# A change to a kernel

A Trainium2 kernel in raw Bass. Each change is traced through the code before it is run; then its result is given, and at the end why.

## The inputs

From the reference program:

~~~python
kernel_name = 'mk_gnn_preln_d4_gnn_r32_779d95'
~~~

The reference program's inputs, by name, type and shape:

~~~text
x: float32 [50000, 64]
src: int32 [50000]
dst: int32 [50000]
edge_attr_3: float32 [50000, 3]
L0_gnn_W: float32 [64, 64]
L0_gnn_b: float32 [64]
L0_gnn_prelu_a: float32 [1]
L1_gnn_weight: float32 [64, 64]
L1_gnn_bias: float32 [64]
L2_gnn_We1: float32 [129, 64]
L2_gnn_be1: float32 [64]
L2_gnn_We2: float32 [64, 64]
L2_gnn_be2: float32 [64]
L2_gnn_Wa: float32 [64, 1]
L2_gnn_ba: float32 [1]
L2_gnn_Wn1: float32 [128, 64]
L2_gnn_bn1: float32 [64]
L2_gnn_Wn2: float32 [64, 64]
L2_gnn_bn2: float32 [64]
L3_gnn_W: float32 [64, 64]
L3_gnn_b: float32 [64]
~~~

## The kernel

This version passes the check below.

~~~python
from contextlib import ExitStack
import concourse.bass as bass
from concourse import mybir
F32 = mybir.dt.float32
F16 = mybir.dt.float16
I32 = mybir.dt.int32
ALU = mybir.AluOpType
ACT = mybir.ActivationFunctionType
AX = mybir.AxisListType
P = 128
N = 50000
E = 50000
D = 64
C = 392
FULL = N // C
REST = N - FULL * C
ROWS = P * C
DUMP = ROWS
EPS = 1e-5
PAIRS = C // 2
RING = 7
CHUNK = 14
CHUNKS = C // CHUNK
CW = CHUNK * D
NRING = 4
ZW = CW // 2
W2 = 2 * D
L0, L1, L2, L3 = range(4)
def wait(eng, sem, value):
    if not (isinstance(value, int) and value <= 0):
        eng.wait_ge(sem, value)
def pipeline(eng, steps, ring, stages):
    for s in range(ring):
        for lag, stage in stages:
            if s >= lag:
                stage(s - lag, s - lag, 0)
    with eng.Fori(1, steps // ring) as i:
        for s in range(ring):
            for lag, stage in stages:
                stage(i * ring + (s - lag), (s - lag) % ring, i + (s - lag) // ring)
    for s in range(max(lag for lag, _ in stages)):
        for lag, stage in stages:
            if s < lag:
                stage(steps + s - lag, (s - lag) % ring, steps // ring + (s - lag) // ring)
def linker(eng, sem, before):
    count = [before]
    def link(ins):
        count[0] = count[0] + 1
        ins.then_inc(sem, 1)
        eng.wait_ge(sem, count[0])
    return link
def gnn_kernel(nc, x, src, dst, edge_attr, W0, b0, prelu_a, W1, b1, We1, be1, We2, be2, Wa, ba,
               Wn1, bn1, Wn2, bn2, W3, b3, out):
    table = [nc.dram_tensor(f"table{l}", [ROWS, D], F32, kind="Internal").ap() for l in range(4)]
    acc = [[nc.dram_tensor(f"acc{l}_{k}", [ROWS + P, D], F32, kind="Internal").ap() for k in range(2)]
           for l in range(4)]
    def by_partition(t):
        return t[0:ROWS, :].rearrange("(p t) d -> p (t d)", p=P)
    with ExitStack() as ctx:
        def sb(name, shape, dt=F32):
            return ctx.enter_context(nc.sbuf_tensor(name, shape, dt))
        def sem(name):
            return ctx.enter_context(nc.semaphore(name))
        xr = sb("x_resident", [P, C * D])
        index = [sb("dst_index", [P, C], I32), sb("src_index", [P, C], I32)]
        meta = [sb(f"meta{k}", [P, C, 4]) for k in range(2)]
        target = sb("target", [P, C], I32)
        dinv = [sb(f"dinv{k}", [P, C]) for k in range(2)]
        rdeg = sb("rdeg", [P, C])
        radial = sb("radial", [P, C])
        colf = sb("colf", [P, P])
        col16 = sb("col16", [P, C], F16)
        pcol = sb("pcol", [P, 1])
        dumprow = sb("dumprow", [P, 1])
        tri = sb("tri", [P, P])
        zero = sb("zero", [P, ZW])
        expo = sb("exponent", [P, 1])
        ext = sb("ident_wa", [P, P + 2])
        ident = ext[:, 0:P]
        mats = ("W0", "W1", "W3", "We1s", "We1d", "We2", "Wn1h", "Wn1a", "Wn2")
        bd = {n: sb(f"bd_{n}", [P, P]) for n in mats}
        wrad = sb("w_radial", [P, D])
        bias = [sb(f"bias{l}", [P, D]) for l in range(4)]
        be1c, be2c, bn1c, bac, alpha, nalpha = (sb(n, [P, 1]) for n in
                                                ("be1c", "be2c", "bn1c", "bac", "alpha", "nalpha"))
        ARENA = 18 * CW + 8 * CHUNK
        arena = sb("arena", [P, ARENA])
        used = [0]
        def part(n):
            used[0] += n
            assert used[0] <= ARENA, used[0]
            return arena[:, used[0] - n:used[0]]
        e_int = [part(4).bitcast(I32) for _ in range(RING)]
        e_sct = [part(2).bitcast(I32) for _ in range(RING)]
        e_flt = [part(8) for _ in range(RING)]
        e_meta = [part(8) for _ in range(RING)]
        e_rank = [part(2) for _ in range(RING)]
        e_att = [part(2) for _ in range(RING)]
        e_row = [[part(W2) for _ in range(RING)] for _ in range(2)]
        e_msg = [part(W2) for _ in range(RING)]
        e_eq = [part(2 * P) for _ in range(RING)]
        e_raw = [part(W2) for _ in range(RING)]
        e_T = [part(2 * P) for _ in range(2)]
        e_X = [part(W2) for _ in range(RING)]
        e_sig1 = [part(P) for _ in range(2)]
        e_sig2 = [part(P) for _ in range(2)]
        e_h1 = [part(P) for _ in range(2)]
        e_h2 = [part(P) for _ in range(2)]
        hot = [part(P + C).bitcast(F16) for _ in range(2)]
        junk = [[part(P) for _ in range(2)] for _ in range(2)]
        edge_used = used[0]
        attr = part(3 * C)
        tmp = [part(C) for _ in range(4)]
        tmpi = part(C).bitcast(I32)
        used[0] = 0
        n_a = [[part(CW) for _ in range(2)] for _ in range(2)]
        n_b = part(CW)
        n_T, n_y, n_r, n_h = ([part(CW) for _ in range(2)] for _ in range(4))
        n_q = [part(CW) for _ in range(NRING)]
        n_s = part(CW)
        n_m, n_v = ([part(CHUNK) for _ in range(NRING)] for _ in range(2))
        psum = ctx.enter_context(nc.psum_tensor("psum", [P, 8, 512], F32))
        p_hist = psum[:, 0, 0:C]
        p_key = [psum[:, 1 + k, :] for k in range(2)]
        p_sum = [psum[:, 3 + k, 0:W2] for k in range(2)]
        p_T = psum[:, 5, 0:2 * P]
        p_mlp = [psum[:, 6, 0:P], psum[:, 7, 0:P]]
        p_nat = psum[:, 0, 0:P + 2]
        flat = psum[:, :, :].rearrange("p b c -> p (b c)")
        p_nT = [flat[:, 2048 * 0 + 1024 * k:1024 * k + CW] for k in range(2)]
        p_nO = [flat[:, 2048 + 1024 * k:2048 + 1024 * k + CW] for k in range(2)]
        x_loaded, edges_loaded, weights_loaded = sem("x_loaded"), sem("edges_loaded"), sem("weights_loaded")
        pad_clear, iota_done, setup_step, setup_pow = (sem(n) for n in
                                                       ("pad_clear", "iota_done", "setup_step", "setup_pow"))
        zero_ready, zeroed = sem("zero_ready"), sem("zeroed")
        flipped, flip_copied = sem("flipped"), sem("flip_copied")
        squares = sem("attr_squares")
        meta_ready, onehot, counted = sem("meta_ready"), sem("onehot"), sem("counted")
        ranked, distance, target_made, target_kept = (sem(n) for n in
                                                      ("ranked", "distance", "target_made", "target_kept"))
        rows_ready = sem("rows_ready")
        gathered = [sem(f"gathered{s}") for s in range(RING)]
        key_spread, equal, summed, msg_ready = (sem(n) for n in ("key_spread", "equal", "summed", "msg_ready"))
        added = [sem(f"added{k}") for k in range(2)]
        flipped_rows, rows_T, radial_term = sem("flipped_rows"), sem("rows_T"), sem("radial_term")
        mlp1, sig1, act1, mlp2, sig2, act2 = (sem(n) for n in ("mlp1", "sig1", "act1", "mlp2", "sig2", "act2"))
        natural, att_ready, weighted = sem("natural"), sem("att_ready"), sem("weighted")
        loaded = [sem(f"loaded{k}") for k in range(NRING)]
        agg_T, agg_T_kept, agg_out = sem("agg_T"), sem("agg_T_kept"), sem("agg_out")
        z_out, z_sig, z_ready = sem("z_out"), sem("z_sig"), sem("z_ready")
        o_read, biased, rectified, x_new = sem("o_read"), sem("biased"), sem("rectified"), sem("x_new")
        x_part, x_sum, var_sum, norm_step, mean_ready = (sem(n) for n in
                                                         ("x_part", "x_sum", "var_sum", "norm_step", "mean_ready"))
        centred, squared, var_ready, rstd_ready, h_ready = (sem(n) for n in
                                                            ("centred", "squared", "var_ready", "rstd_ready", "h_ready"))
        stored = [sem(f"stored{k}") for k in range(NRING)]
        out_stored = sem("out_stored")
        sources = [[], [acc[0][0], acc[0][1]], [acc[1][0], acc[1][1]], [acc[2][0], acc[2][1], table[2]],
                   [acc[3][0], acc[3][1]]]
        targets = [[table[0], acc[0][0]], [table[1], acc[1][0]], [table[2]], [table[3]]]
        HALF = CHUNKS // NRING
        loads_before = [16 * HALF * sum(len(s) for s in sources[:n]) for n in range(6)]
        stores_before = [16 * HALF * sum(len(t) for t in targets[:n]) for n in range(5)]
        counts_plus, hist_closed = sem("counts_plus"), sem("hist_closed")
        wait_over, wait_over_v = sem("wait_over"), sem("wait_over_v")
        meta_built, weights_clear = sem("meta_built"), sem("weights_clear")
        parts = ((0, 96), (96, 112), (112, FULL))
        def filled(a, w):
            return a[0:FULL * C, :].rearrange("(p t) d -> p (t d)", t=C)
        def rest(a):
            return a[FULL * C:N, :].rearrange("(p t) d -> p (t d)", p=1)
        def bias_of(n):
            return bias[n - 1][:, :].unsqueeze(1).to_broadcast([P, CHUNK, D])
        def pair(t, j):
            return t[:, j * W2:(j + 1) * W2]
        def cols(c):
            return bass.ds(c * CHUNK, CHUNK)
        def spread(t, n):
            return t.unsqueeze(2).to_broadcast([P, n, D])
        def grid(t, n=CHUNK):
            return t.rearrange("p (t d) -> p t d", d=D) if len(t.shape) == 2 else t
        def x_of(c):
            return xr[:, bass.ds(c * CW, CW)]
        def last_use(q, slot):
            return q if slot == 0 else q - 1
        def key_of(l):
            return 1 if l == L2 else 0
        tables_in = [1, 1, 2, 1]
        gathers_before = [16 * 2 * (PAIRS // RING) * sum(tables_in[:l]) for l in range(4)]
        Z_FIRST = C * D // ZW
        ZERO0 = 16 * (Z_FIRST + 3)
        ZERO_ALL = ZERO0 + 16 * 5 * (Z_FIRST + 1)
        EDGE_LOADS = 16 * 4 * 3
        WEIGHT_LOADS = 16 * (2 * len(mats) + 2 + 1 + 4 + 6 + 2)
        block = ctx.enter_context(nc.Block())
        @block.sync
        def _(sp):
            src2, dst2 = (a.rearrange("(n o) -> n o", o=1) for a in (src, dst))
            todo = [(attr, edge_attr, 3), (index[0], dst2, 1), (index[1], src2, 1)]
            for tile, a, w in todo:
                sp.dma_start(tile[0:96, :], filled(a, w)[0:96, :]).then_inc(edges_loaded, 16)
            sp.dma_start(xr[0:96, :], filled(x, D)[0:96, :]).then_inc(x_loaded, 16)
            sp.wait_ge(pad_clear, 1)
            for tile, a, w in todo:
                for lo, hi in parts[1:]:
                    sp.dma_start(tile[lo:hi, :], filled(a, w)[lo:hi, :]).then_inc(edges_loaded, 16)
                sp.dma_start(tile[FULL:P, 0:REST * w], rest(a)).then_inc(edges_loaded, 16)
            for lo, hi in parts[1:]:
                sp.dma_start(xr[lo:hi, :], filled(x, D)[lo:hi, :]).then_inc(x_loaded, 16)
            sp.dma_start(xr[FULL:P, 0:REST * D], rest(x)).then_inc(x_loaded, 16)
            def clear(a):
                with sp.Fori(0, Z_FIRST) as i:
                    sp.dma_start(by_partition(a)[:, bass.ds(i * ZW, ZW)], zero[:, :]).then_inc(zeroed, 16)
            def clear_spare(a):
                sp.dma_start(a[DUMP:DUMP + P, :], zero[:, 0:D]).then_inc(zeroed, 16)
            sp.wait_ge(zero_ready, 1)
            clear(acc[0][1])
            for a in (acc[0][0], acc[0][1], acc[1][0]):
                clear_spare(a)
            for n in range(5):
                if n == 1:
                    for a in (acc[1][1], acc[2][0], acc[2][1], acc[3][0], acc[3][1]):
                        clear(a)
                        clear_spare(a)
                    sp.wait_ge(counts_plus, 2)
                    sp.wait_ge(target_kept, PAIRS)
                if n:
                    for k in range(2):
                        sp.wait_ge(added[k], 16 * PAIRS * n)
                def load(c, slot, turn, n=n):
                    wait(sp, agg_T, (n - 1) * CHUNKS + c - (0 if n == 3 else 1))
                    for buf, a in zip((n_a[0][slot % 2], n_a[1][slot % 2], n_b), sources[n]):
                        sp.dma_start(buf, by_partition(a)[:, bass.ds(c * CW, CW)]).then_inc(loaded[slot], 16)
                def store(c, slot, turn, n=n):
                    sp.wait_ge(h_ready, n * CHUNKS + c + 1)
                    for a in targets[n]:
                        sp.dma_start(by_partition(a)[:, bass.ds(c * CW, CW)],
                                     n_h[slot % 2]).then_inc(stored[slot], 16)
                def store_out(c, slot, turn):
                    sp.wait_ge(x_new, 3 * CHUNKS + c + 1)
                    for lo, hi in ((0, 112), (112, FULL)):
                        sp.dma_start(filled(out, D)[lo:hi, bass.ds(c * CW, CW)],
                                     xr[lo:hi, bass.ds(c * CW, CW)]).then_inc(out_stored, 16)
                stages = [(0, load)] if n else []
                stages.append((4, store if n < 4 else store_out))
                pipeline(sp, CHUNKS, NRING, stages)
            sp.dma_start(rest(out), xr[FULL:P, 0:REST * D]).then_inc(out_stored, 16)
            sp.wait_ge(out_stored, 16 * (2 * CHUNKS + 1))
        @block.gpsimd
        def _(pool):
            nc.gpsimd.iota(tmpi, [[1, C]], base=0, channel_multiplier=0).then_inc(iota_done, 1)
            pool.wait_ge(setup_step, 1)
            nc.gpsimd.iota(tmpi, [[1, C]], base=0, channel_multiplier=C).then_inc(iota_done, 1)
            nc.gpsimd.iota(e_int[0][:, 0:1], [[0, 1]], base=0, channel_multiplier=1)
            nc.gpsimd.iota(e_int[0][:, 1:2], [[0, 1]], base=DUMP, channel_multiplier=1)
            nc.gpsimd.memset(expo[:, :], -0.5).then_inc(iota_done, 1)
            def power(t, k):
                pool.wait_ge(counts_plus, k + 1)
                nc.gpsimd.tensor_tensor(t[:, :], t[:, :], expo[:, 0:1].to_broadcast([P, C]),
                                        ALU.pow).then_inc(setup_pow, 1)
            power(dinv[0], 0)
            for n in range(5):
                def add_bias(c, slot, turn, n=n):
                    pool.wait_ge(o_read, (n - 1) * CHUNKS + c + 1)
                    nc.gpsimd.tensor_tensor(grid(n_y[slot % 2]), grid(n_y[slot % 2]), bias_of(n),
                                            ALU.add).then_inc(biased, 1)
                def centre(c, slot, turn, n=n):
                    pool.wait_ge(mean_ready, n * CHUNKS + c + 1)
                    nc.gpsimd.tensor_tensor(grid(n_q[slot]), grid(x_of(c)), spread(n_m[slot], CHUNK),
                                            ALU.subtract).then_inc(centred, 1)
                def rstd(c, slot, turn):
                    pool.wait_ge(var_ready, 3 * CHUNKS + c + 1)
                    nc.gpsimd.tensor_tensor(n_v[slot], n_v[slot], expo[:, 0:1].to_broadcast([P, CHUNK]),
                                            ALU.pow).then_inc(rstd_ready, 1)
                pipeline(pool, CHUNKS, NRING, {0: [(0, centre)], 1: [(0, add_bias), (1, centre)],
                                               2: [(0, add_bias), (1, centre)], 3: [(0, centre), (1, rstd)],
                                               4: [(0, add_bias)]}[n])
                if n < 4:
                    l = n
                    def gather(q, slot, turn, l=l):
                        pool.wait_ge(rows_ready, l * PAIRS + q + 1)
                        pool.sem_inc(wait_over, 1)
                        for k in range(tables_in[l]):
                            for j in range(2):
                                nc.gpsimd.indirect_dma_start(
                                    out=e_row[k][slot][:, j * D:(j + 1) * D], out_offset=None, in_=table[l][:, :],
                                    in_offset=bass.IndirectOffsetOnAxis(
                                        ap=e_int[slot][:, 2 * k + j:2 * k + j + 1], axis=0),
                                ).then_inc(gathered[slot], 16)
                    def add(q, slot, turn, l=l):
                        pool.wait_ge(msg_ready, l * PAIRS + q + 1)
                        if l in (L0, L2):
                            pool.wait_ge(target_made, key_of(l) * PAIRS + q + 1)
                        for j in range(2):
                            wait(pool, added[j], 16 * (l * PAIRS + q))
                            pool.sem_inc(wait_over, 1)
                            nc.gpsimd.indirect_dma_start(
                                out=acc[l][j][:, :],
                                out_offset=bass.IndirectOffsetOnAxis(ap=e_sct[slot][:, j:j + 1], axis=0),
                                in_=e_msg[slot][:, j * D:(j + 1) * D], in_offset=None,
                                compute_op=ALU.add).then_inc(added[j], 16)
                    pool.wait_ge(zeroed, ZERO0 if l == 0 else ZERO_ALL)
                    pipeline(pool, PAIRS, RING, [(0, gather), (4 if l == L2 else 3, add)])
                    if l == 0:
                        power(dinv[1], 1)
        @block.scalar
        def _(act):
            def load(dst_, src_):
                act.dma_start(dst_, src_).then_inc(weights_loaded, 16)
            act.wait_ge(weights_clear, 1)
            blocks = {"W0": W0, "W1": W1, "W3": W3, "We1s": We1[0:D, :], "We1d": We1[D:2 * D, :], "We2": We2,
                      "Wn1h": Wn1[D - D:D, :], "Wn1a": Wn1[D:2 * D, :], "Wn2": Wn2}
            for name in mats:
                for h in range(2):
                    load(bd[name][h * D:(h + 1) * D, h * D:(h + 1) * D], blocks[name])
            for h in range(2):
                load(ext[h * D:(h + 1) * D, P + h:P + h + 1], Wa)
            load(wrad[:, :], We1[2 * D:2 * D + 1, :].to_broadcast([P, D]))
            for l, b in enumerate((b0, b1, bn2, b3)):
                load(bias[l][:, :], b.rearrange("(o d) -> o d", o=1).to_broadcast([P, D]))
            for t, b in ((be1c, be1), (be2c, be2), (bn1c, bn1)):
                for h in range(2):
                    load(t[h * D:(h + 1) * D, :], b.rearrange("(d o) -> d o", o=1))
            for t, b in ((bac, ba), (alpha, prelu_a)):
                load(t[:, :], b.rearrange("(o d) -> o d", o=1).to_broadcast([P, 1]))
            act.wait_ge(edges_loaded, EDGE_LOADS)
            nc.scalar.activation(attr, attr, ACT.Square).then_inc(squares, 1)
            def index_load(k):
                def stage(q, slot, turn):
                    wait(act, counted, k * PAIRS + q - RING + 1)
                    nc.scalar.copy(e_meta[slot].rearrange("p (a b) -> p a b", b=4),
                                   meta[k][:, bass.ds(2 * q, 2), :]).then_inc(meta_ready, 1)
                return stage
            act.wait_ge(meta_built, 1)
            pipeline(act, PAIRS, RING, [(0, index_load(0))])
            for n in range(5):
                def keep_T(c, slot, turn, n=n):
                    g = (n - 1) * CHUNKS + c
                    act.wait_ge(agg_T, g + 1)
                    wait(act, agg_out, g - 1)
                    last = nc.scalar.copy(n_T[slot % 2], p_nT[0 if n == 3 else slot % 2])
                    if n == 3:
                        last = nc.scalar.copy(n_y[slot % 2], p_nT[1])
                    last.then_inc(agg_T_kept, 1)
                def rectify(c, slot, turn):
                    act.wait_ge(biased, c + 1)
                    nc.scalar.activation(n_r[slot % 2], n_y[slot % 2], ACT.Relu, scale=-1.0)
                    nc.scalar.activation(n_y[slot % 2], n_y[slot % 2], ACT.Relu).then_inc(rectified, 1)
                def z_sigmoid(c, slot, turn):
                    act.wait_ge(z_out, c + 1)
                    nc.scalar.activation(n_r[slot % 2], p_nO[0], ACT.Sigmoid, bias=bn1c[:, 0:1]).then_inc(z_sig, 1)
                def square(c, slot, turn, n=n):
                    act.wait_ge(centred, n * CHUNKS + c + 1)
                    wait(act, var_ready, n * CHUNKS + c)
                    nc.scalar.activation(n_s, n_q[slot], ACT.Square).then_inc(squared, 1)
                def root(c, slot, turn, n=n):
                    act.wait_ge(var_ready, n * CHUNKS + c + 1)
                    nc.scalar.activation(n_v[slot], n_v[slot], ACT.Sqrt).then_inc(rstd_ready, 1)
                stages = []
                if n:
                    stages.append((0, keep_T))
                if n == 1:
                    stages.append((1, rectify))
                if n == 3:
                    stages.append((1, z_sigmoid))
                if n < 3:
                    stages.append((3, root))
                if n < 4:
                    stages.append((2, square))
                pipeline(act, CHUNKS, NRING, stages)
                if n == 4:
                    break
                l, k = n, key_of(n)
                if l == L1:
                    act.wait_ge(target_kept, PAIRS)
                for s in range(NRING):
                    act.wait_ge(stored[s], stores_before[l + 1])
                def rows(q, slot, turn, l=l, k=k):
                    for j in range(2):
                        wait(act, added[j], 16 * (l * PAIRS + q - RING + 1))
                    two = bass.ds(2 * q, 2)
                    nc.scalar.copy(e_int[slot][:, 0:2], index[1][:, two])
                    if l == L2:
                        nc.scalar.copy(e_int[slot][:, 2:4], index[0][:, two])
                        nc.scalar.copy(e_flt[slot][:, 4:6], radial[:, two])
                    if l in (L1, L3):
                        nc.scalar.copy(e_sct[slot], target[:, two])
                    nc.scalar.copy(e_flt[slot][:, 0:4].rearrange("p (a b) -> p a b", b=2),
                                   meta[k][:, two, 0:2]).then_inc(rows_ready, 1)
                def keep_target(q, slot, turn):
                    act.wait_ge(target_made, q + 1)
                    nc.scalar.copy(target[:, bass.ds(2 * q, 2)], e_sct[slot]).then_inc(target_kept, 1)
                def message(q, slot, turn, l=l):
                    act.wait_ge(summed, l * PAIRS + q + 1)
                    nc.scalar.copy(e_msg[slot], p_sum[slot % 2]).then_inc(msg_ready, 1)
                def keep_rows_T(q, slot, turn):
                    act.wait_ge(flipped_rows, q + 1)
                    wait(act, mlp1, last_use(q, slot))
                    nc.scalar.copy(e_T[slot % 2], p_T).then_inc(rows_T, 1)
                def sigmoid1(q, slot, turn):
                    act.wait_ge(mlp1, q + 1)
                    wait(act, act1, last_use(q, slot))
                    nc.scalar.activation(e_sig1[slot % 2], p_mlp[0], ACT.Sigmoid,
                                         bias=be1c[:, 0:1]).then_inc(sig1, 1)
                def sigmoid2(q, slot, turn):
                    act.wait_ge(mlp2, q + 1)
                    wait(act, act2, last_use(q, slot))
                    nc.scalar.activation(e_sig2[slot % 2], p_mlp[1], ACT.Sigmoid,
                                         bias=be2c[:, 0:1]).then_inc(sig2, 1)
                def attention(q, slot, turn):
                    act.wait_ge(natural, q + 1)
                    nc.scalar.activation(e_att[slot], p_nat[:, P:P + 2], ACT.Sigmoid,
                                         bias=bac[:, 0:1]).then_inc(att_ready, 1)
                if l == L2:
                    pipeline(act, PAIRS, RING, [(0, rows), (2, keep_rows_T), (3, sigmoid2), (2, sigmoid1),
                                                (3, attention), (3, message)])
                elif l == L0:
                    pipeline(act, PAIRS, RING, [(0, rows), (0, index_load(1)), (2, keep_target), (2, message)])
                else:
                    pipeline(act, PAIRS, RING, [(0, rows), (2, message)])
        @block.vector
        def _(dve):
            nc.vector.memset(xr[96:P, REST * D:], 0.0)
            for t, w in ((attr, 3), (index[0], 1), (index[1], 1)):
                last = nc.vector.memset(t[96:P, REST * w:], 0)
            last.then_inc(pad_clear, 1)
            for name in mats:
                nc.vector.memset(bd[name][:, :], 0.0)
            nc.vector.memset(ext[:, P:P + 2], 0.0).then_inc(weights_clear, 1)
            nc.vector.memset(zero[:, :], 0.0).then_inc(zero_ready, 1)
            link = linker(dve, setup_step, 0)
            dve.wait_ge(iota_done, 1)
            link(nc.vector.tensor_copy(tmp[0], tmpi))
            nc.vector.tensor_copy(colf[:, :], tmp[0][:, 0:P])
            link(nc.vector.tensor_copy(col16[:, :], tmp[0]))
            dve.wait_ge(iota_done, 3)
            link(nc.vector.tensor_copy(pcol[:, :], e_int[0][:, 0:1]))
            link(nc.vector.tensor_copy(dumprow[:, :], e_int[0][:, 1:2]))
            nc.vector.tensor_scalar(ident, colf[:, :], pcol[:, 0:1], None, ALU.is_equal)
            nc.vector.tensor_scalar(tri[:, :], colf[:, :], pcol[:, 0:1], None, ALU.is_lt)
            pad = tmp[3]
            link(nc.vector.tensor_copy(pad, tmpi))
            link(nc.vector.tensor_scalar(pad, pad, float(E), None, ALU.is_ge))
            dve.wait_ge(edges_loaded, EDGE_LOADS)
            for k in range(2):
                key, dist, hi, lo = (meta[k][:, :, j] for j in range(4))
                a, b, r = tmp[0], tmp[1], tmp[2]
                link(nc.vector.tensor_copy(a, index[k][:, :]))
                link(nc.vector.scalar_tensor_tensor(out=key, in0=pad, scalar=dumprow[:, 0:1], in1=a,
                                                    op0=ALU.mult, op1=ALU.add))
                link(nc.vector.tensor_scalar(dist, key, dumprow[:, 0:1], None, ALU.subtract))
                link(nc.vector.tensor_scalar(b, a, 1.0 / C, None, ALU.mult))
                link(nc.vector.tensor_copy(tmpi, b))
                link(nc.vector.tensor_copy(b, tmpi))
                link(nc.vector.scalar_tensor_tensor(out=r, in0=b, scalar=-float(C), in1=a,
                                                    op0=ALU.mult, op1=ALU.add))
                link(nc.vector.tensor_scalar(a, r, 0.0, None, ALU.is_lt))
                link(nc.vector.tensor_tensor(b, b, a, ALU.subtract))
                link(nc.vector.scalar_tensor_tensor(out=r, in0=a, scalar=float(C), in1=r,
                                                    op0=ALU.mult, op1=ALU.add))
                link(nc.vector.tensor_scalar(a, r, float(C), None, ALU.is_ge))
                link(nc.vector.tensor_tensor(b, b, a, ALU.add))
                link(nc.vector.scalar_tensor_tensor(out=lo, in0=a, scalar=-float(C), in1=r,
                                                    op0=ALU.mult, op1=ALU.add))
                last = link(nc.vector.scalar_tensor_tensor(out=hi, in0=pad, scalar=float(2 * P), in1=b,
                                                           op0=ALU.mult, op1=ALU.add))
            dve.wait_ge(squares, 1)
            nc.vector.tensor_reduce(radial[:, :], attr.rearrange("p (t d) -> p t d", d=3), axis=AX.X,
                                    op=ALU.add).then_inc(meta_built, 1)
            def one_hots(k):
                def stage(q, slot, turn):
                    g = k * PAIRS + q
                    dve.wait_ge(meta_ready, g + 1)
                    wait(dve, counted, k * PAIRS + last_use(q, slot))
                    buf = hot[slot % 2]
                    for j in range(2):
                        nc.vector.tensor_scalar(buf[:, j * P:(j + 1) * P], col16[:, 0:P],
                                                e_meta[slot][:, 4 * j + 2:4 * j + 3], None, ALU.is_equal)
                        last = nc.vector.tensor_scalar(buf[:, 2 * P + j * C:2 * P + (j + 1) * C], col16[:, :],
                                                       e_meta[slot][:, 4 * j + 3:4 * j + 4], None, ALU.is_equal)
                    last.then_inc(onehot, 1)
                return stage
            def finalise(k):
                dve.wait_ge(hist_closed, k + 1)
                last = nc.vector.tensor_scalar(dinv[k][:, :], p_hist, 1.0, None, ALU.add)
                last.then_inc(counts_plus, 1)
                if k == 0:
                    link(nc.vector.tensor_scalar(rdeg[:, :], p_hist, 1.0, None, ALU.max))
                    link(nc.vector.reciprocal(rdeg[:, :], rdeg[:, :]))
            pipeline(dve, PAIRS, RING, [(0, one_hots(0))])
            finalise(0)
            dve.wait_ge(weights_loaded, WEIGHT_LOADS)
            for m, name in enumerate(("W0", "W3")):
                dve.wait_ge(flipped, 2)
                nc.vector.tensor_copy(bd[name][:, :], p_sum[m])
            nc.vector.tensor_scalar(nalpha[:, :], alpha[:, :], -1.0, None, ALU.mult).then_inc(flip_copied, 1)
            dve.wait_ge(flip_copied, 1)
            dve.wait_ge(x_loaded, 16 * 4)
            for n in range(5):
                def scale(c, slot, turn, n=n):
                    g = (n - 1) * CHUNKS + c
                    factor = {1: dinv[0], 2: dinv[1], 4: rdeg}[n]
                    dve.wait_ge(agg_out, g + 1)
                    wait(dve, x_new, g - 1)
                    nc.vector.tensor_tensor(grid(n_y[slot % 2]), grid(p_nO[slot % 2]),
                                            spread(factor[:, cols(c)], CHUNK), ALU.mult).then_inc(o_read, 1)
                def activate_z(c, slot, turn):
                    dve.wait_ge(z_sig, c + 1)
                    nc.vector.scalar_tensor_tensor(out=n_r[slot % 2], in0=p_nO[0], scalar=bn1c[:, 0:1],
                                                   in1=n_r[slot % 2], op0=ALU.add,
                                                   op1=ALU.mult).then_inc(z_ready, 1)
                def residual(c, slot, turn, n=n):
                    g = (n - 1) * CHUNKS + c
                    xc = x_of(c)
                    if n == 1:
                        dve.wait_ge(rectified, c + 1)
                        nc.vector.tensor_tensor(xc, xc, n_y[slot % 2], ALU.add).then_inc(x_part, 1)
                        dve.wait_ge(x_part, c + 1)
                        nc.vector.scalar_tensor_tensor(out=xc, in0=n_r[slot % 2], scalar=nalpha[:, 0:1], in1=xc,
                                                       op0=ALU.mult, op1=ALU.add).then_inc(x_new, 1)
                    elif n == 3:
                        dve.wait_ge(agg_out, g + 1)
                        nc.vector.tensor_tensor(xc, xc, p_nO[1], ALU.add).then_inc(o_read, 1)
                        dve.wait_ge(o_read, g + 1)
                        nc.vector.tensor_tensor(grid(xc), grid(xc), bias_of(n), ALU.add).then_inc(x_new, 1)
                    elif n:
                        dve.wait_ge(biased, g + 1 - (CHUNKS if n == 4 else 0))
                        nc.vector.tensor_tensor(xc, xc, n_y[slot % 2], ALU.add).then_inc(x_new, 1)
                    if n == 4:
                        return
                    if n:
                        dve.wait_ge(x_new, g + 1)
                        dve.sem_inc(wait_over_v, 1)
                    nc.vector.tensor_reduce(n_m[slot], grid(xc), axis=AX.X, op=ALU.add).then_inc(x_sum, 1)
                    dve.wait_ge(x_sum, n * CHUNKS + c + 1)
                    nc.vector.tensor_scalar(n_m[slot], n_m[slot], 1.0 / D, None, ALU.mult).then_inc(mean_ready, 1)
                def variance(c, slot, turn, n=n):
                    g = n * CHUNKS + c
                    dve.wait_ge(squared, g + 1)
                    dve.sem_inc(wait_over_v, 1)
                    nc.vector.tensor_reduce(n_v[slot], grid(n_s), axis=AX.X, op=ALU.add).then_inc(var_sum, 1)
                    dve.wait_ge(var_sum, g + 1)
                    nc.vector.tensor_scalar(n_v[slot], n_v[slot], 1.0 / D, EPS, ALU.mult,
                                            ALU.add).then_inc(var_ready, 1)
                def normalise(c, slot, turn, n=n):
                    g = n * CHUNKS + c
                    link = linker(dve, norm_step, {0: c * 2, 1: c * 2 + 2 * CHUNKS, 2: c + 4 * CHUNKS, 3: 0}[n])
                    dve.wait_ge(rstd_ready, g + 1)
                    if n < 3:
                        link(nc.vector.reciprocal(n_v[slot], n_v[slot]))
                    if n < 2:
                        link(nc.vector.tensor_tensor(n_v[slot], n_v[slot], dinv[n][:, cols(c)], ALU.mult))
                    before = stores_before[n] + 16 * len(targets[n]) * (turn + 1 if slot >= 2 else turn)
                    wait(dve, stored[(slot + 2) % NRING], before)
                    nc.vector.scalar_tensor_tensor(out=grid(n_h[slot % 2]), in0=grid(n_q[slot]), scalar=0.0,
                                                   in1=spread(n_v[slot], CHUNK), op0=ALU.max,
                                                   op1=ALU.mult).then_inc(h_ready, 1)
                if n < 2:
                    dve.wait_ge(setup_pow, n + 1)
                stages = [(0, activate_z if n == 3 else scale)] if n else []
                stages.append((1, residual))
                if n < 4:
                    stages += [(2, variance), (3, normalise)]
                pipeline(dve, CHUNKS, NRING, stages)
                if n == 4:
                    break
                l = n
                def equality(q, slot, turn, l=l):
                    dve.wait_ge(key_spread, l * PAIRS + q + 1)
                    g = key_of(l) * PAIRS + q
                    keys = [p_key[slot % 2][:, j * P:(j + 1) * P] for j in range(2)]
                    if l in (L0, L2):
                        for j in range(2):
                            last = nc.vector.scalar_tensor_tensor(
                                out=junk[slot % 2][j], in0=keys[j], scalar=e_flt[slot][:, 2 * j:2 * j + 1],
                                in1=tri[:, :], op0=ALU.is_equal, op1=ALU.mult, accum_out=e_rank[slot][:, j:j + 1])
                        last.then_inc(ranked, 1)
                    for j in range(2):
                        last = nc.vector.tensor_scalar(e_eq[slot][:, j * P:(j + 1) * P], keys[j],
                                                       e_flt[slot][:, 2 * j:2 * j + 1], None, ALU.is_equal)
                    last.then_inc(equal, 1)
                    if l in (L0, L2):
                        dve.wait_ge(ranked, g + 1)
                        nc.vector.scalar_tensor_tensor(
                            out=e_rank[slot], in0=e_rank[slot], scalar=0.0, in1=e_flt[slot][:, 1:4:2],
                            op0=ALU.is_equal, op1=ALU.mult).then_inc(distance, 1)
                        dve.wait_ge(distance, g + 1)
                        nc.vector.tensor_scalar(e_sct[slot], e_rank[slot], dumprow[:, 0:1], None,
                                                ALU.add).then_inc(target_made, 1)
                def radial_part(q, slot, turn):
                    dve.wait_ge(rows_ready, L2 * PAIRS + q + 1)
                    nc.vector.tensor_tensor(grid(e_X[slot]), wrad[:, :].unsqueeze(1).to_broadcast([P, 2, D]),
                                            spread(e_flt[slot][:, 4:6], 2), ALU.mult).then_inc(radial_term, 1)
                def silu1(q, slot, turn):
                    dve.wait_ge(sig1, q + 1)
                    wait(dve, mlp2, last_use(q, slot))
                    nc.vector.scalar_tensor_tensor(out=e_h1[slot % 2], in0=p_mlp[0], scalar=be1c[:, 0:1],
                                                   in1=e_sig1[slot % 2], op0=ALU.add,
                                                   op1=ALU.mult).then_inc(act1, 1)
                def silu2(q, slot, turn):
                    dve.wait_ge(sig2, q + 1)
                    wait(dve, natural, last_use(q, slot))
                    nc.vector.scalar_tensor_tensor(out=e_h2[slot % 2], in0=p_mlp[1], scalar=be2c[:, 0:1],
                                                   in1=e_sig2[slot % 2], op0=ALU.add,
                                                   op1=ALU.mult).then_inc(act2, 1)
                def weigh(q, slot, turn):
                    dve.wait_ge(att_ready, q + 1)
                    nc.vector.tensor_tensor(grid(e_raw[slot]), grid(p_nat[:, 0:P]), spread(e_att[slot], 2),
                                            ALU.mult).then_inc(weighted, 1)
                if l == L2:
                    pipeline(dve, PAIRS, RING, [(0, equality), (0, radial_part), (1, silu2), (0, silu1),
                                                (1, weigh)])
                elif l == L0:
                    pipeline(dve, PAIRS, RING, [(0, equality), (0, one_hots(1))])
                    finalise(1)
                else:
                    pipeline(dve, PAIRS, RING, [(0, equality)])
        @block.tensor
        def _(pe):
            def open_counts(k):
                nc.tensor.matmul(p_hist, zero[:, 0:P], zero[:, 0:C], start=True, stop=False)
            def close_counts():
                nc.tensor.matmul(p_hist, zero[:, 0:P], zero[:, 0:C], start=False,
                                 stop=True).then_inc(hist_closed, 1)
            def count(k):
                def stage(q, slot, turn):
                    pe.wait_ge(onehot, k * PAIRS + q + 1)
                    for j in range(2):
                        last = nc.tensor.matmul(p_hist, hot[slot % 2][:, j * P:(j + 1) * P],
                                                hot[slot % 2][:, 2 * P + j * C:2 * P + (j + 1) * C],
                                                start=False, stop=False)
                    last.then_inc(counted, 1)
                return stage
            pe.wait_ge(zero_ready, 1)
            pe.wait_ge(meta_built, 1)
            open_counts(0)
            pipeline(pe, PAIRS, RING, [(0, count(0))])
            close_counts()
            pe.wait_ge(weights_loaded, WEIGHT_LOADS)
            for m, name in enumerate(("W0", "W3")):
                nc.tensor.transpose(p_sum[m], bd[name][:, :], ident).then_inc(flipped, 1)
            pe.wait_ge(flip_copied, 1)
            for n in range(5):
                def turn_agg(c, slot, turn, n=n):
                    g = (n - 1) * CHUNKS + c
                    pe.wait_ge(loaded[slot], loads_before[n] + 16 * len(sources[n]) * (turn + 1))
                    wait(pe, agg_T_kept, g if n == 3 else g - 1)
                    dest = p_nT[0 if n == 3 else slot % 2]
                    for j in range(CHUNK // 2):
                        for k in range(2):
                            last = nc.tensor.matmul(pair(dest, j), pair(n_a[k][slot % 2], j), ident,
                                                    start=(k == 0), stop=(k == 1), is_transpose=True)
                    if n == 3:
                        for j in range(CHUNK // 2):
                            last = nc.tensor.transpose(pair(p_nT[1], j), pair(n_b, j), ident)
                    last.then_inc(agg_T, 1)
                def product(c, slot, turn, n=n):
                    g = (n - 1) * CHUNKS + c
                    pe.wait_ge(agg_T_kept, g + 1)
                    wait(pe, o_read, g - 1)
                    for j in range(CHUNK // 2):
                        last = nc.tensor.matmul(pair(p_nO[slot % 2], j), pair(n_T[slot % 2], j),
                                                bd[{1: "W0", 2: "W1", 4: "W3"}[n]][:, :], start=True, stop=True)
                    last.then_inc(agg_out, 1)
                def node_mlp(c, slot, turn):
                    g = (3 - 1) * CHUNKS + c
                    pe.wait_ge(agg_T_kept, g + 1)
                    wait(pe, z_ready, c)
                    for lo, hi in ((0, 512), (512, CW)):
                        nc.tensor.matmul(p_nO[0][:, lo:hi], bd["Wn1h"][:, :], n_y[slot % 2][:, lo:hi], start=True, stop=False)
                        last = nc.tensor.matmul(p_nO[0][:, lo:hi], bd["Wn1a"][:, :], n_T[slot % 2][:, lo:hi],
                                                start=False, stop=True)
                    last.then_inc(z_out, 1)
                    pe.wait_ge(z_ready, c + 1)
                    wait(pe, o_read, g)
                    for j in range(CHUNK // 2):
                        last = nc.tensor.matmul(pair(p_nO[1], j), pair(n_r[slot % 2], j), bd["Wn2"][:, :],
                                                start=True, stop=True)
                    last.then_inc(agg_out, 1)
                if n:
                    pipeline(pe, CHUNKS, NRING, [(0, turn_agg), (1, node_mlp if n == 3 else product)])
                if n == 4:
                    break
                l = n
                def spread_key(q, slot, turn, l=l):
                    pe.wait_ge(rows_ready, l * PAIRS + q + 1)
                    wait(pe, equal, l * PAIRS + last_use(q, slot))
                    for j in range(2):
                        last = nc.tensor.transpose(p_key[slot % 2][:, j * P:(j + 1) * P],
                                                   e_flt[slot][:, 2 * j:2 * j + 1].to_broadcast([P, P]), ident)
                    last.then_inc(key_spread, 1)
                def add_up(q, slot, turn, l=l):
                    rows_ = e_raw[slot] if l == L2 else e_row[0][slot]
                    if l == L2:
                        pe.wait_ge(weighted, q + 1)
                    else:
                        pe.wait_ge(gathered[slot], gathers_before[l] + 16 * 2 * tables_in[l] * (turn + 1))
                    pe.wait_ge(equal, l * PAIRS + q + 1)
                    wait(pe, msg_ready, l * PAIRS + last_use(q, slot))
                    for j in range(2):
                        last = nc.tensor.matmul(p_sum[slot % 2][:, j * D:(j + 1) * D],
                                                e_eq[slot][:, j * P:(j + 1) * P],
                                                rows_[:, j * D:(j + 1) * D], start=True, stop=True)
                    last.then_inc(summed, 1)
                def turn_rows(q, slot, turn):
                    pe.wait_ge(gathered[slot], gathers_before[L2] + 16 * 2 * tables_in[L2] * (turn + 1))
                    wait(pe, rows_T, q)
                    for k in range(2):
                        last = nc.tensor.transpose(p_T[:, k * P:(k + 1) * P], e_row[k][slot], ident)
                    last.then_inc(flipped_rows, 1)
                def edge_mlp1(q, slot, turn):
                    pe.wait_ge(rows_T, q + 1)
                    pe.wait_ge(radial_term, q + 1)
                    wait(pe, act1, q)
                    nc.tensor.matmul(p_mlp[0], bd["We1s"][:, :], e_T[slot % 2][:, 0:P], start=True, stop=False)
                    nc.tensor.matmul(p_mlp[0], bd["We1d"][:, :], e_T[slot % 2][:, P:2 * P], start=False, stop=False)
                    nc.tensor.matmul(p_mlp[0], e_X[slot], ident, start=False, stop=True).then_inc(mlp1, 1)
                def edge_mlp2(q, slot, turn):
                    pe.wait_ge(act1, q + 1)
                    wait(pe, act2, q)
                    nc.tensor.matmul(p_mlp[1], bd["We2"][:, :], e_h1[slot % 2], start=True, stop=True).then_inc(mlp2, 1)
                def turn_back(q, slot, turn):
                    pe.wait_ge(act2, q + 1)
                    wait(pe, weighted, q)
                    nc.tensor.matmul(p_nat, e_h2[slot % 2], ext[:, :], start=True, stop=True).then_inc(natural, 1)
                if l == L2:
                    pipeline(pe, PAIRS, RING, [(0, spread_key), (0, turn_rows), (1, edge_mlp2), (0, edge_mlp1),
                                               (1, turn_back), (1, add_up)])
                elif l == L0:
                    open_counts(1)
                    pipeline(pe, PAIRS, RING, [(0, spread_key), (1, count(1)), (0, add_up)])
                    close_counts()
                else:
                    pipeline(pe, PAIRS, RING, [(0, spread_key), (0, add_up)])
_INS = ['x', 'src', 'dst', 'edge_attr_3', 'L0_gnn_W', 'L0_gnn_b', 'L0_gnn_prelu_a', 'L1_gnn_weight', 'L1_gnn_bias',
        'L2_gnn_We1', 'L2_gnn_be1', 'L2_gnn_We2', 'L2_gnn_be2', 'L2_gnn_Wa', 'L2_gnn_ba', 'L2_gnn_Wn1',
        'L2_gnn_bn1', 'L2_gnn_Wn2', 'L2_gnn_bn2', 'L3_gnn_W', 'L3_gnn_b']
def kernel(**inputs):
    import numpy as _np
    import concourse.bacc as _bacc
    from concourse import mybir as _mybir
    from concourse.bass_utils import run_bass_kernel_spmd as _run
    nc = _bacc.Bacc("TRN2", target_bir_lowering=False, num_devices=1)
    arrays, args = {}, []
    for name in _INS:
        a = _np.ascontiguousarray(inputs[name])
        arrays[f"in_{name}"] = a
        args.append(nc.dram_tensor(f"in_{name}", a.shape, _mybir.dt.from_np(a.dtype), kind="ExternalInput").ap())
    out = nc.dram_tensor("out_x", (N, D), F32, kind="ExternalOutput").ap()
    gnn_kernel(nc, *args, out)
    r = _run(nc, [arrays], core_ids=[0])
    return r.results[0]["out_x"]
~~~

## The check

Each version is built for the chip and then run in the instruction-level simulator with its race detector on. The run must end, and the outputs must be finite and agree with the reference within bounds. A version can fail by a data race, a semaphore race, a deadlock, NaN or inf, wrong values, a read of memory that it has not written, or a refusal by the build. The simulator fills memory that was never written with NaN and refuses most reads of bytes that still belong to an earlier tile.

## Change 1, to the kernel above

~~~diff
--- before.py
+++ after.py
@@ -30,15 +30,17 @@
     if not (isinstance(value, int) and value <= 0):
         eng.wait_ge(sem, value)
 def pipeline(eng, steps, ring, stages):
-    for s in range(ring):
+    most = max(lag for lag, _ in stages)
+    peeled = max(1, -(-most // ring))
+    for s in range(peeled * ring):
         for lag, stage in stages:
             if s >= lag:
-                stage(s - lag, s - lag, 0)
-    with eng.Fori(1, steps // ring) as i:
+                stage(s - lag, (s - lag) % ring, (s - lag) // ring)
+    with eng.Fori(peeled, steps // ring) as i:
         for s in range(ring):
             for lag, stage in stages:
                 stage(i * ring + (s - lag), (s - lag) % ring, i + (s - lag) // ring)
-    for s in range(max(lag for lag, _ in stages)):
+    for s in range(most):
         for lag, stage in stages:
             if s < lag:
                 stage(steps + s - lag, (s - lag) % ring, steps // ring + (s - lag) // ring)
@@ -231,19 +233,9 @@
                     wait(sp, agg_T, (n - 1) * CHUNKS + c - (0 if n == 3 else 1))
                     for buf, a in zip((n_a[0][slot % 2], n_a[1][slot % 2], n_b), sources[n]):
                         sp.dma_start(buf, by_partition(a)[:, bass.ds(c * CW, CW)]).then_inc(loaded[slot], 16)
-                def store(c, slot, turn, n=n):
-                    sp.wait_ge(h_ready, n * CHUNKS + c + 1)
-                    for a in targets[n]:
-                        sp.dma_start(by_partition(a)[:, bass.ds(c * CW, CW)],
-                                     n_h[slot % 2]).then_inc(stored[slot], 16)
-                def store_out(c, slot, turn):
-                    sp.wait_ge(x_new, 3 * CHUNKS + c + 1)
-                    for lo, hi in ((0, 112), (112, FULL)):
-                        sp.dma_start(filled(out, D)[lo:hi, bass.ds(c * CW, CW)],
-                                     xr[lo:hi, bass.ds(c * CW, CW)]).then_inc(out_stored, 16)
-                stages = [(0, load)] if n else []
-                stages.append((4, store if n < 4 else store_out))
-                pipeline(sp, CHUNKS, NRING, stages)
+                if n:
+                    pipeline(sp, CHUNKS, NRING, [(0, load)])
+            sp.wait_ge(x_new, 4 * CHUNKS)
             sp.dma_start(rest(out), xr[FULL:P, 0:REST * D]).then_inc(out_stored, 16)
             sp.wait_ge(out_stored, 16 * (2 * CHUNKS + 1))
         @block.gpsimd
@@ -356,6 +348,16 @@
                 def root(c, slot, turn, n=n):
                     act.wait_ge(var_ready, n * CHUNKS + c + 1)
                     nc.scalar.activation(n_v[slot], n_v[slot], ACT.Sqrt).then_inc(rstd_ready, 1)
+                def store(c, slot, turn, n=n):
+                    act.wait_ge(h_ready, n * CHUNKS + c + 1)
+                    for a in targets[n]:
+                        act.dma_start(by_partition(a)[:, bass.ds(c * CW, CW)],
+                                      n_h[slot % 2]).then_inc(stored[slot], 16)
+                def store_out(c, slot, turn):
+                    act.wait_ge(x_new, 3 * CHUNKS + c + 1)
+                    for lo, hi in ((0, 112), (112, FULL)):
+                        act.dma_start(filled(out, D)[lo:hi, bass.ds(c * CW, CW)],
+                                      xr[lo:hi, bass.ds(c * CW, CW)]).then_inc(out_stored, 16)
                 stages = []
                 if n:
                     stages.append((0, keep_T))
@@ -367,6 +369,9 @@
                     stages.append((3, root))
                 if n < 4:
                     stages.append((2, square))
+                    stages.append((5, store))
+                else:
+                    stages.append((3, store_out))
                 pipeline(act, CHUNKS, NRING, stages)
                 if n == 4:
                     break
~~~

### Trace

1. The diff in order.
   - `pipeline`: adds `most` and `peeled`; the prologue runs `peeled * ring` steps with modulo slots and floor turns, `Fori` starts at `peeled`, and the epilogue runs `most` steps.
   - SP: loses `store`/`store_out`, keeps `load` (agg_T, n_a, n_b, loaded), and gains `sp.wait_ge(x_new, 4 * CHUNKS)` before the `rest(out)` store.
   - Scalar: gains `store` (h_ready, n_h, stored, table/acc) at lag 5 and `store_out` (x_new, xr, out, out_stored) at lag 3.

2. `pipeline` arithmetic. CHUNKS = 392/14 = 28, NRING = 4, giving 7 turns.
   - With lag 5, `most` = 5 and `peeled` = 2. The prologue covers s = 0..7, so store handles c = 0,1,2 there. c=0 comes at s=5 with slot 0, turn 0.
   - `Fori(2, 7)`: at i=2, s=0, store gets c = 3, slot (-5)%4 = 3, turn 2-2 = 0. The last body step, i=6, s=3, gives c = 22, slot 2, turn 5.
   - Epilogue s=0 gives c = 23, slot 3, turn 5; s=4 gives c = 27, slot 3, turn 6. All 28 chunks appear once.
   - SP `[(0, load)]` has `most` = 0, `peeled` = 1 and an empty epilogue, so 28 loads.
   - Edge pipelines have lag at most 4 under ring 7, so `peeled` = 1 and nothing changes.

3. Can the scalar queue now block itself? Scalar step s runs keep_T(s), rectify or z_sigmoid(s-1), root(s-3), square(s-2), store(s-5). DVE step s runs scale(s), residual(s-1), variance(s-2), normalise(s-3).
   - normalise(c), at DVE step c+3, waits on `stored[(slot + 2) % NRING]` for chunk c-2. That store is at scalar step c+3, behind keep_T(c+3), rectify(c+2), root(c) and square(c+1).
   - rectify(c+2) needs scale(c+2), DVE step c+2. root(c) needs variance(c), DVE step c+2. square(c+1) needs residual(c+1), DVE step c+2. store(c-2) needs h_ready from normalise(c-2), DVE step c+1. None needs normalise(c).
   - keep_T(c+3) needs turn_agg(c+3). PE reaches it after product(c+1), which needs scales only up to c-1. No cycle.

4. Turn n = 0. There is no keep_T. normalise(2) waits for stored[0] >= 32 (two targets); store(0) is at scalar step 5 after root(2) and square(3). square(3) needs residual(3), DVE step 4; normalise(2) is DVE step 5. In the epilogue, normalise(27) needs store(25), scalar epilogue s=2, after root(27). It closes on `stages.append((5, store))`.

5. Turn n = 3. DVE step c+3 starts with activate_z(c+3), needing z_sigmoid(c+3) at scalar step c+4.
   - Before that, scalar must pass store(c-2), needing h_ready(c-2) from DVE step c+1, and keep_T(c+4). The latter needs turn_agg(c+4), behind node_mlp(c+2), whose z_ready and o_read come from DVE step c+2.
   - turn_agg(c+4) needs agg_T_kept for c+3, already issued on scalar. node_mlp(c+3) then gives z_out. The round resolves without normalise(c). `rstd` is on gpsimd and needs only var_ready.

6. Turn n = 4. store_out(s-3) follows keep_T(s) and needs residual(s-3), DVE step s-2, behind scale(s-2). That needs product(s-2), at PE step s-1, fed by keep_T(s-2) and turn_agg(s-1). All come before scalar step s's store. No stall.

7. n_h reuse. normalise(c) waits for `stores_before[n] + 16 * len(targets[n]) * (...)`, which counts every target of c-2. For c=6 (slot 2, turn 1) the count is 2 turns on stored[0], meaning chunks 0 and 4. store(c+4) waits for h_ready(c+4), after normalise(c+2) has seen store(c) whole, so two chunks never share one count in flight. All increments of `stored` now come from one issuer.

8. Do loads on SP see stores issued by scalar? `acc[0][0]` and `table[2]` are stored by scalar and loaded by SP. Scalar waits `stored[s]` to `stores_before[l + 1]` before its first `rows`. rows_ready opens the gather and, through summed and msg_ready, the adds. SP waits `added[k]` at 16*196*n. The chain holds across queues. Arena reuse by edge buffers follows the same rows_ready; late reads of n_h are closed by the waits on `stored`.

9. What did the removed SP stores hold back? Formerly SP waited h_ready to 28 before the n == 1 clears. Now five `clear(a)`/`clear_spare(a)` groups follow the first 59 DMAs at once, on the same `zeroed`.
   - Z_FIRST = 25088/448 = 56; ZERO0 = 16*59 = 944; ZERO_ALL = 944 + 16*5*57 = 5504.
   - gpsimd at l = 0 waits for `zeroed` at 944. Can later clears help meet it? The Trainium skill's DMA page states that DMAs in flight sharing one semaphore can fill a count before an earlier one has fully landed. By that rule 944 alone does not prove that acc[0][1] is clear.
   - Was that wait ordered before the later clears formerly? The old h_ready wait followed gpsimd's `centre`, but nothing carried gpsimd's `zeroed` wait to SP. So the later increments were already unordered with the wait; what changed is their distance in time.
   - In time, gpsimd gets there only after the 196-pair histogram (`pipeline(act, PAIRS, RING, [(0, index_load(0))])`) and 28 node chunks. The first 59 DMAs, 229 KB each, take tens of microseconds. They will have landed, so values should be right. A strict detector could still object: this remains a possibility of B or C.

10. Do the earlier clears touch live bytes? They write acc[1][1], acc[2][*] and acc[3][*], and read `zero`, written once. Scalar's n = 1 store writes acc[1][0] rows below DUMP, disjoint from its spare rows. Adds at l = 1 wait for ZERO_ALL, which needs every clear.

11. The final stores. x_new counts 28 in each of n = 1..4, so 112 is `4 * CHUNKS`, reached only after the last residual; `rest(out)` then reads finished xr rows. out_stored is raised by 56 scalar stores and one SP store. Its only wait is 16*57 = 912, the whole total, so no partial mixture passes. Rows 0..126 and the remainder are disjoint in `out`.

12. Legality. Both stores are plain fp32 copies from SBUF to DRAM, with no cast or accumulate. The Trainium skill's DMA page allows plain copies issued from SP or ACT. Offsets use `bass.ds` on the scalar loop's own index. No new SBUF space is taken.

13. Weighing. Queue order, slots, counts and cross-queue chains hold. The riskiest new access is scalar's read of `n_h[slot % 2]` against normalise two chunks later, closed by `wait(dve, stored[(slot + 2) % NRING], before)`. The remaining doubt is the intermediate `zeroed` wait at 944 with later increments now much closer. It was not ordered before either, so a pass is the likelier forecast, with a semaphore race next.

Verdict before the run: it passes the check (chance of passing: 69 in 100).

### Result

The version failed with a semaphore race.

~~~text
SemaphoreRace: Pool (I-484) waits for semaphore $108 zeroed >= 944, which can be met by SP (I-79) (incremented it to 16), SP (I-79) (incremented it to 32), SP (I-79) (incremented it to 48), SP (I-79) (incremented it to 64), SP (I-79) (incremented it to 80), SP (I-79) (incremented it to 96), SP (I-79) (incremented it to 112), SP (I-79) (incremented it to 128), SP (I-79) (incremented it to 144), SP (I-79) (incremented it to 160), SP (I-79) (incremented it to 176), SP (I-79) (incremented it to 192), SP (I-79) (incremented it to 208), SP (I-79) (incremented it to 224), SP (I-79) (incremented it to 240), SP (I-79) (incremented it to 256), SP (I-79) (incremented it to 272), SP (I-79) (incremented it to 288), SP (I-79) (incremented it to 304), SP (I-79) (incremented it to 320), SP (I-79) (incremented it to 336), SP (I-79) (incremented it to 352), SP (I-79) (incremented it to 368), SP (I-79) (in
~~~

## Trying a fix

The message, cut mid-list, says that Pool's `zeroed` >= 944 can be met by SP increments in more than one way. `ZERO0` is 16 * (56 + 3) = 944, the first 59 clears; the `n == 1` clears raise the same semaphore. Step 9 saw this but took the old order for equally loose. Formerly SP's stores followed those clears on its queue, `normalise` waited for `stored`, and SP waited for `h_ready` 28, which likely put the later increments after the counted ones. Moving `store` to scalar cut that path, leaving the later clears unheld. SP must see all 944 before the second group; waiting there supplies exactly this order, while `stored` and `loaded` already have waits between their turns.

~~~diff
--- before.py
+++ after.py
@@ -222,4 +222,5 @@
             for n in range(5):
                 if n == 1:
+                    sp.wait_ge(zeroed, ZERO0)
                     for a in (acc[1][1], acc[2][0], acc[2][1], acc[3][0], acc[3][1]):
                         clear(a)
~~~

SP's wait counts every increment issued up to that point, so each later increment is ordered after all 59 counted clears, and Pool's 944 can no longer be filled by them. Nothing that raises `zeroed` to 944 depends on a later SP line, so no deadlock follows. The count does not change. The remaining risk is a second race hidden by this one, from stores now issued by scalar; the `stored`, `added` and `x_new` chains appear to hold. Chance of passing: 85 in 100.

The patched version passed the check.

The run confirms that `sp.wait_ge(zeroed, ZERO0)` cures the race; the patched version was not run on a chip. It gives up overlap between the two groups of clears. Pool waiting for `ZERO_ALL` at l = 0 would be another place to mend, untested, holding the first gathers for every clear. "In more than one way" guesses at left-out lines: the printed part lists only I-79, and the second group follows from the code.

## Why change 1 failed

An increment that a wait leaves uncounted is safe when ordered after the wait or after the increments counted. The second held before: the Trainium skill's DMA page makes each engine's increment land after that engine's earlier writes, so a full `stored` count from a 128-partition store (16 engines) covered the clears queued earlier, and SP's wait for `h_ready` 28, which followed such counts through `normalise`, put the second group after them. Chip harm is unclear: the histogram and 28 chunks make an unfinished clear improbable, but do not exclude it.

The trace in hindsight. Step 9 went wrong. It found the wait, the count 944 and the shared-semaphore rule, then held that "the later increments were already unordered with the wait; what changed is their distance in time". It asked only whether Pool's wait reached SP. The other question was whether the first 59 had completed before the later ones were issued. Step 7 even noted that all increments of `stored` now come from one issuer, without asking what the old issuer's queue position proved.

Step 9 also weighed tens of microseconds against the histogram, which does not order a semaphore, and step 13 turned that into a pass. Its sentence "It was not ordered before either" repeats the error of step 9. Step 9's size of 229 KB holds for 56 of the 59 DMAs; the three spare clears move 33 KB each. The slot, turn and deadlock arguments that decide steps 2 to 7 hold. Step 9 left a failure open as a second possibility, and step 13 named a semaphore race next; that was the result, and the patched version does not have it.

To carry over. When DMAs move to another issuing queue, check what their completion waits proved about earlier DMAs on the old queue, above all where an intermediate count on a shared semaphore depends on those earlier DMAs finishing before later increments are issued.
